# Ordering of the weight-scale preparation chains (QKV and output projection) in a hand-scheduled attention plus FP4 FFN kernel

A Trainium2 kernel in raw Bass, reviewed for correctness before it was run.

## The reference

~~~python
import numpy as np
import jax
import jax.numpy as jnp
def _softmax(x, axis=-1):
    return jax.nn.softmax(x, axis=axis)
def _gelu(x):
    return jax.nn.gelu(x, approximate=True)
def _silu(x):
    return jax.nn.silu(x)
def _sigmoid(x):
    return jax.nn.sigmoid(x)
def _layernorm(x, axis=-1, eps=1e-05):
    m = jnp.mean(x, axis=axis, keepdims=True)
    v = jnp.var(x, axis=axis, keepdims=True)
    return (x - m) / jnp.sqrt(v + eps)
def _scatter_add(tgt, idx, src, axis=0):
    return tgt.at[idx].add(src)
def _segment_sum(src, seg, n):
    return jax.ops.segment_sum(src, seg, n)
kernel_name = 'mk_prb_d1_jaxref_r2_d10c29'
def setup_inputs(seed: int=0):
    np.random.seed(seed)
    _w = jnp.asarray
    def _L0_attn_setup():
        import jax, jax.numpy as jnp
        import numpy as np
        B, S, D, H = (4, 1024, 512, 16)
        HD = D // H
        key = jax.random.key(seed)
        ks = jax.random.split(key, 5)
        s = 1.0 / np.sqrt(D)
        return {'x': jax.random.normal(ks[0], (B, S, D), dtype=jnp.float32), 'W_attn': jax.random.normal(ks[1], (D, 3 * D), dtype=jnp.float32) * s, 'b_attn': jnp.zeros((3 * D,), dtype=jnp.float32), 'W_proj': jax.random.normal(ks[2], (D, D), dtype=jnp.float32) * s, 'b_proj': jnp.zeros((D,), dtype=jnp.float32)}
    _L0_attn_in = _L0_attn_setup()
    def _L0_ffn_setup():
        import jax, jax.numpy as jnp
        import numpy as np
        BLOCK = 16
        _GRID = jnp.array([0.0, 0.5, 1.0, 1.5, 2.0, 3.0, 4.0, 6.0], dtype=jnp.float32)
        _MID = jnp.array([0.25, 0.75, 1.25, 1.75, 2.5, 3.5, 5.0], dtype=jnp.float32)
        def fp4_quant_dequant(x):
            shape = x.shape
            xb = x.reshape(shape[:-1] + (shape[-1] // BLOCK, BLOCK))
            scale = jnp.max(jnp.abs(xb), axis=-1, keepdims=True) / 6.0
            scale = jnp.maximum(scale, jnp.float32(1e-12))
            xn = xb / scale
            idx = jnp.searchsorted(_MID, jnp.abs(xn))
            q = _GRID[idx] * jnp.sign(xn) * scale
            return q.reshape(shape)
        def fp4_linear(x, w):
            xq = fp4_quant_dequant(x)
            wq = fp4_quant_dequant(w)
            return jnp.einsum('bsk,nk->bsn', xq, wq)
        key = jax.random.key(seed)
        k1, k2, k3, k4 = jax.random.split(key, 4)
        H, I = (512, 1408)
        x = jax.random.normal(k1, (4, 2048, H), dtype=jnp.float32)
        w_gate = jax.random.normal(k2, (I, H), dtype=jnp.float32) * 0.02
        w_up = jax.random.normal(k3, (I, H), dtype=jnp.float32) * 0.02
        w_down = jax.random.normal(k4, (H, I), dtype=jnp.float32) * 0.02
        return {'x': x, 'w_gate': w_gate, 'w_up': w_up, 'w_down': w_down}
    _L0_ffn_in = _L0_ffn_setup()
    _d = {'L0_attn_x': _L0_attn_in['x'], 'L0_attn_W_attn': _L0_attn_in['W_attn'], 'L0_attn_b_attn': _L0_attn_in['b_attn'], 'L0_attn_W_proj': _L0_attn_in['W_proj'], 'L0_attn_b_proj': _L0_attn_in['b_proj'], 'L0_ffn_w_gate': _L0_ffn_in['w_gate'], 'L0_ffn_w_up': _L0_ffn_in['w_up'], 'L0_ffn_w_down': _L0_ffn_in['w_down']}
    _x0 = _d['L0_attn_x']
    _d['L0_attn_x'] = jax.random.normal(jax.random.fold_in(jax.random.key(seed), 1), (8, 1024, 512), dtype=_x0.dtype)
    del _x0
    return _d
def reference(L0_attn_x, L0_attn_W_attn, L0_attn_b_attn, L0_attn_W_proj, L0_attn_b_proj, L0_ffn_w_gate, L0_ffn_w_up, L0_ffn_w_down):
    def _L0_attn_ref(x, W_attn, b_attn, W_proj, b_proj):
        import jax, jax.numpy as jnp
        import numpy as np
        B, S, D, H = (4, 1024, 512, 16)
        HD = D // H
        Bx, Sx, Dx = x.shape
        qkv = x @ W_attn + b_attn
        q, k, v = jnp.split(qkv, 3, axis=-1)
        q = q.reshape(Bx, Sx, H, HD).transpose(0, 2, 1, 3)
        k = k.reshape(Bx, Sx, H, HD).transpose(0, 2, 1, 3)
        v = v.reshape(Bx, Sx, H, HD).transpose(0, 2, 1, 3)
        att = jnp.einsum('bhqd,bhkd->bhqk', q, k) * HD ** (-0.5)
        causal = jnp.tril(jnp.ones((Sx, Sx), dtype=bool))
        att = jnp.where(causal[None, None], att, -jnp.inf)
        att = jax.nn.softmax(att, axis=-1)
        y = jnp.einsum('bhqk,bhkd->bhqd', att, v)
        y = y.transpose(0, 2, 1, 3).reshape(Bx, Sx, Dx)
        return y @ W_proj + b_proj
    def _L0_ffn_ref(x, w_gate, w_up, w_down):
        import jax, jax.numpy as jnp
        import numpy as np
        BLOCK = 16
        _GRID = jnp.array([0.0, 0.5, 1.0, 1.5, 2.0, 3.0, 4.0, 6.0], dtype=jnp.float32)
        _MID = jnp.array([0.25, 0.75, 1.25, 1.75, 2.5, 3.5, 5.0], dtype=jnp.float32)
        def fp4_quant_dequant(x):
            shape = x.shape
            xb = x.reshape(shape[:-1] + (shape[-1] // BLOCK, BLOCK))
            scale = jnp.max(jnp.abs(xb), axis=-1, keepdims=True) / 6.0
            scale = jnp.maximum(scale, jnp.float32(1e-12))
            xn = xb / scale
            idx = jnp.searchsorted(_MID, jnp.abs(xn))
            q = _GRID[idx] * jnp.sign(xn) * scale
            return q.reshape(shape)
        def fp4_linear(x, w):
            xq = fp4_quant_dequant(x)
            wq = fp4_quant_dequant(w)
            return jnp.einsum('bsk,nk->bsn', xq, wq)
        gate = fp4_linear(x, w_gate)
        y = fp4_linear(x, w_up)
        h = jax.nn.silu(gate) * y
        return fp4_linear(h, w_down)
    x = L0_attn_x
    xn = _layernorm(x, axis=-1)
    x = x + _L0_attn_ref(xn, L0_attn_W_attn, L0_attn_b_attn, L0_attn_W_proj, L0_attn_b_proj) + _L0_ffn_ref(xn, L0_ffn_w_gate, L0_ffn_w_up, L0_ffn_w_down)
    return x
_drawn_inputs = setup_inputs
def setup_inputs(seed=0):
    import zlib
    import numpy as np
    out = dict(_drawn_inputs(seed))
    spreads = {'L0_attn_b_attn': (0.0, 0.1), 'L0_attn_b_proj': (0.0, 0.1)}
    factors = {}
    for name, (base, spread) in spreads.items():
        noise = np.random.default_rng([zlib.crc32(name.encode()), seed]).standard_normal(out[name].shape)
        drawn = base * np.exp(spread * noise) if base else spread * noise
        out[name] = jnp.asarray(drawn.astype(out[name].dtype))
    for name, factor in factors.items():
        out[name] = (out[name] * factor).astype(out[name].dtype)
    return out
~~~

## The kernel before

This version read memory that it had not written, or went out of bounds:

~~~text
RuntimeError: Attempt to read data for sbuf tensor arena (id: 6) accessed memory that's uninitialized
~~~

Parts that the change does not touch are left out, as marked.

~~~python
from contextlib import ExitStack
import concourse.bass as bass
from concourse import mybir
ALU = mybir.AluOpType
ACT = mybir.ActivationFunctionType
F32 = mybir.dt.float32
F16 = mybir.dt.float16
U32 = mybir.dt.uint32
I32 = mybir.dt.int32
AX_X = mybir.AxisListType.X
AX_XY = mybir.AxisListType.XY
ABSMAX = bass.bass_isa.ReduceOp.absmax
P = 128
D = 512
KC = D // P
S = 1024
NT = S // P
NH = 16
HD = 32
HG = 4
NC = NH // HG
FF = 1408
FB = FF // P
BLK = 16
GW = 352
HALF = 512
EPS = 1e-5
FLOOR = 1e-12
EXPO = 0x7F800000
LN2 = 0.6931471805599453
P_LIFT = 15
X_LIFT = 16.0
M_ROW = 2.0 ** 15
Q_TOP = 2.0 ** 12
W_TOP = 2.0 ** 9
H_TOP = 2.0 ** 10
ROUND = 1.5 * 2.0 ** 22
NUDGE = 1.0 + 2.0 ** -22
NEG = -1.0e30
LATE = {"pe_done": 0.18, "act_done": 0.16, "dve_done": 0.15, "pool_done": 0.1}
# ... lines 41 to 127 left out
):
    NB = x.shape[0]
    NTOK = NB * NT
    NU = NB * NC
    xt = x.rearrange("b (n p) d -> (b n) p d", p=P)
    ot = out.rearrange("b (n p) d -> (b n) p d", p=P)
    part = nc.dram_tensor("part_scratch", [NTOK, P, D], F32, kind="Internal").ap()
    gu_scr = nc.dram_tensor("gu_scratch", [2, 2 * FF, D], F16, kind="Internal").ap()
    wd_scr = nc.dram_tensor("wd_scratch", [2, D, FF], F16, kind="Internal").ap()
    with ExitStack() as ctx:
        handles = {}
        def sem(name):
            handles[name] = ctx.enter_context(nc.semaphore(name))
# ... lines 141 to 146 left out
        arena = ctx.enter_context(nc.sbuf_tensor("arena", [P, 53200], F32))
# ... lines 148 to 164 left out
            if len(shape) == 1:
                return ap
            names = "abcd"[:len(shape)]
            return ap.rearrange(f"p ({' '.join(names)}) -> p {' '.join(names)}",
                                **{k: s for k, s in zip(names[1:], shape[1:])})
        G = room(45056)
        wa = [f16(G + 12288 * i, KC, 3 * D) for i in range(2)]
        xT = f16(G + 24576, 2, KC, S)
        fresh = f16(G + 40960, 2, 2, HALF)
        gu = [f16(G + 22528 * i, KC, 2 * FF) for i in range(2)]
        K = room(49152)
        qs = f16(K, 3, 2, HG, HALF)
        ks = f16(K + 24576, 3, 2, HG, HALF)
        wd = [f16(K + 11264 * i, FB, D) for i in range(2)]
        EARLY = NU % 3
        xqT = f16(K + 24576 + 8192 * EARLY, 2, 2, KC, P)
        hs = f32(K + 24576 + 8192 * EARLY + 4096, 2, 4, FF // BLK)
        h16 = [f16(K + 24576 + 8192 * ((EARLY + 1 + i) % 3), 2 * FF) for i in range(2)]
        V = room(NT * NH * 66 * 2)
        v_ = f16(V, NT, NH, 66)
        hT = f16(V, 2, 2 * FF)
        sg = f32(V + 11264, 2, GW)
        NY = 5
        Y = room(4096 * NY)
        yT = f16(Y, NY, 2, 2, HALF)
        x0 = f32(Y, NT, D)
        E = room(24576)
        pp = [f16(E + 12288 * i, 3, HG, HALF) for i in range(2)]
        wa32 = f32(E, KC, 3 * D)
        hb = f32(E, 2, FF)
        hv = f32(E + 11264, 2, FF)
        NP32 = 3
        F = room(12288)
        p32 = f32(F, NP32, 2, HALF)
        wp32 = f32(F, KC, D)
        brow = f32(F + 8192, 2, P)
        he = f32(F, FF)
        b16 = f16(F, 2, NC, P)
        base = f32(F + 5632, 2, D)
        bias_p = f32(F + 9728, D)
        wp = [f16(room(4096), KC, D) for _ in range(2)]
        NXIN = 4
        xin = f32(room(2048 * NXIN), NXIN, D)
        y32 = f32(room(3072), 3, 8, HD)
        y16 = f16(room(4096), 2, 2, HALF)
        pair16 = f16(room(4096), 2, 2, D)
        ob = f32(room(4096), 2, D)
        qv = f32(room(4096), 2, D)
        qe = f32(room(2048), D)
        ident = f32(room(512), P)
        ident16 = f16(room(256), P)
        mask = f32(room(512), P)
        junk = f16(room(512), 2, P)
        stat = f32(room(NTOK * 8), NTOK, 2)
        rstd = f32(room(NTOK * 4), NTOK)
        bcol = f32(room(48), 12)
        mdiag = f32(room(128), 32)
        mrest = f32(room(256), 2, 32)
        mm = f32(room(64), 16)
        mhl = f16(room(64), 32)
        mrow = f16(room(512), 2, P)
        bnb = f32(room(32), 8)
        lnw = f32(room(48), 3, 4)
        xs = f32(room(1024), 2, 4, D // BLK)
        wacc = f32(room(160), 40)
        amax = f32(room(32), 8)
        gmax = f32(room(32), 8)
        def column():
            return f32(room(4), 1)
        eps, q_scale, q_inv, w_scale, s_scale, p_scale, p_out = (column() for _ in range(7))
        gate_scale, gate_out, up_scale, up_inv, down_scale, down_inv = (column() for _ in range(6))
        h_floor, h_out = column(), column()
        hrow = f32(room(64), 4, 4)
        rsum = f32(room(96), 3, 8)
        banks = [ctx.enter_context(nc.psum_tensor(f"bank{i}", [P, 2, 512], F32)) for i in range(4)]
        sbank, tbank, ybank, fbank = (t[:, :, :] for t in banks)
        got = {}
        def known(*keys):
            if any(k not in got for k in keys):
                return None
            return plan.ready([got[k] for k in keys])
        def latest(*times):
            return None if None in times else max(times, default=0.0)
        def run(chain):
            def resume():
                for wait in chain:
                    return hold(wait)
            def hold(wait):
                when = wait() if callable(wait) else plan.ready([wait])
                if when is None:
                    plan.at(plan.now + 0.25, lambda: hold(wait))
                elif when > plan.now + 1e-9:
                    plan.at(when, (lambda: hold(wait)) if callable(wait) else resume)
                else:
                    resume()
            resume()
        def now():
            return 0.0
        def c_act(n, aps=0):
            return n / 1200 + 0.052 + 0.094 * aps
        def c_dve(n, aps=0):
            return n / 960 + 0.068 + 0.06 * aps
        def c_dve2(n, aps=0):
            return n / 1920 + 0.068 + 0.06 * aps
        def c_tt(n):
            return n * 0.00203 + 0.04
        def c_mm(n):
            return n / 2400 + 0.003
        def constants():
            t = pool.put(lambda e: e.memset(ident, 0.0), cost=0.3)
            got["ident"] = pool.put(lambda e: e.affine_select(
                ident, ident, pattern=[[1, P]], compare_op=ALU.not_equal, fill=1.0, base=0,
                channel_multiplier=-1), t, cost=0.3)
            t = pool.put(lambda e: e.memset(mask, 0.0), cost=0.3)
            got["mask"] = pool.put(lambda e: e.affine_select(
                mask, mask, pattern=[[-1, P]], compare_op=ALU.is_ge, fill=NEG, base=0,
                channel_multiplier=1), t, cost=0.3)
            got["m_row"] = pool.put(lambda e: e.memset(ks[96:98, :, :, :, :], M_ROW), got["mask"], cost=13.0)
            dve.put(lambda e: e.memset(v_[:, :, :, HD:HD + 1], 1.0), cost=0.2)
            dve.put(lambda e: e.memset(mrest, -3.0e38), cost=0.1)
            got["consts"] = dve.put(lambda e: e.memset(eps, EPS), cost=0.1)
            got["ident16"] = dve.put(lambda e: e.tensor_copy(ident16, ident), got["ident"], cost=0.2)
        def pow2(top, scale, inverse, src, *after):
            t = dve.put(lambda e: e.tensor_scalar(inverse.bitcast(U32), src.bitcast(U32), EXPO, None,
                                                  op0=ALU.bitwise_and), *after, cost=0.07)
            t = dve.put(lambda e: e.reciprocal(scale, inverse), t, cost=0.07)
            t = dve.put(lambda e: e.tensor_scalar(scale, scale, top, None, op0=ALU.mult), t, cost=0.07)
            return dve.put(lambda e: e.tensor_scalar(inverse, inverse, 1.0 / top, None, op0=ALU.mult), t, cost=0.07)
        def times(dst, src, by, by2, *after):
            return dve.put(lambda e: e.tensor_scalar(dst, src, by, by2, op0=ALU.mult,
                                                     op1=ALU.bypass if by2 is None else ALU.mult), *after, cost=0.13)
        def two_parts(hi, lo, src, n, *after):
            t = act.put(lambda e: e.activation(hi, src, ACT.Copy), *after, cost=c_act(n))
            yield t
            eng, cost = sooner(n)
            return eng.put(lambda e: e.tensor_tensor(lo, src, hi, op=ALU.subtract), t, *after, cost=cost)
        def sooner(n):
            on_dve = max(dve.clock, plan.now) + c_dve(n) + DVE_SHY < max(pool.clock, plan.now) + c_tt(n)
            return (dve, c_dve(n)) if on_dve else (pool, c_tt(n))
        l_pair = [landing(f"pair_moved{i}") for i in range(2)]
        r_pair = Ring(plan, [[], []])
        fill = Ring(plan, [[], []])
        fillbank = [fbank[:, i, :] for i in range(2)]
        l_wa = [landing(f"wa_landed{k}") for k in range(2 * KC)]
        l_wp = landing("wp_landed")
        l_b = landing("b_landed")
        reg = {}
        def attention_weights():
            wav = w_attn.rearrange("(k p) n -> k p n", p=P)
            here = []
            for k in range(KC):
                for i in range(2):
                    cols = slice(i * 768, (i + 1) * 768)
                    here.append((k, cols, sp.dma(l_wa[2 * k + i], wa32[:, k, cols], wav[k, :, cols], kib=384)))
            bv = b_attn.rearrange("(c p) -> c p", p=P)
            sp.dma(l_b, brow[0:8, 0, :], bv[0:8], kib=4)
            b_here = sp.dma(l_b, brow[0:4, 1, :], bv[8:12], kib=2)
            run(projection_weights())
            for n, (k, cols, t) in enumerate(here):
                yield t
                t = dve.put(lambda e, n=n, k=k, cols=cols: e.tensor_reduce(
                    wacc[:, n:n + 1], wa32[:, k, cols], axis=AX_X, op=ALU.max, apply_absolute_value=True), t,
                    cost=c_dve(768))
            t_acc = t
            yield b_here
            by_channel = ob[0:8, 0, 0:P]
            t = dve.put(lambda e: e.tensor_copy(by_channel.rearrange("c (p h) -> c p h", h=HG),
                                                brow[0:8, 0, :].rearrange("c (h p) -> c p h", h=HG)), b_here, cost=0.2)
            yield t
            f, free = fill.take()
            pe.put(lambda e: e.transpose(fbank[:, f, 0:8], by_channel, ident[0:8, 0:8]), t, b_here, got["ident"], *free,
                   cost=0.1, signal=False)
            tb = pe.put(lambda e: e.transpose(fbank[:, f, 8:12], brow[0:4, 1, :], ident[0:4, 0:4]), cost=0.1)
            tb = dve.put(lambda e: e.tensor_copy(bcol, fbank[:, f, 0:12]), tb, cost=0.1)
            fill.free[f] = [tb]
            dve.put(lambda e: e.tensor_reduce(amax[:, 0:1], wacc[:, 0:2 * KC], axis=AX_X, op=ALU.max), t_acc,
                    cost=0.1)
            t = dve.put(lambda e: e.tensor_reduce(amax[:, 1:2], bcol, axis=AX_X, op=ALU.max,
                                                  apply_absolute_value=True), tb, cost=0.1)
            t = pool.put(lambda e: e.partition_all_reduce(gmax[:, 0:2], amax[:, 0:2], P, ABSMAX), t, got["m_row"],
                         cost=0.4)
            yield t
            t = dve.put(lambda e: e.scalar_tensor_tensor(gmax[:, 0:1], gmax[:, 0:1], float(D), gmax[:, 1:2],
                                                         op0=ALU.mult, op1=ALU.add), t, cost=0.1)
            t = dve.put(lambda e: e.tensor_scalar(gmax[:, 0:1], gmax[:, 0:1], 0.25, None, op0=ALU.max), t, cost=0.1)
            t = pow2(Q_TOP, q_scale, q_inv, gmax[:, 0:1], t)
            t_w = times(w_scale, q_scale, 1.0 / X_LIFT, None, t)
            got["bcol"] = times(bcol, bcol, q_scale, None, t)
            t = times(s_scale, q_inv, q_inv, HD ** -0.5, t)
            def load_scale(e):
                reg["s_scale"] = e.alloc_register("s_scale")
                return e.reg_load(reg["s_scale"], s_scale[0:1, :].bitcast(I32))
            act.put(load_scale, t, signal=False)
            act.put(lambda e: e.preload_act_table_set("natural_log_exp_and_others"), signal=False)
            for g, what in [(0, 1), (0, 0), (1, 1), (1, 0), (0, 2), (1, 2), (2, 1), (2, 0), (3, 1), (3, 0), (2, 2), (3, 2)]:
                col = slice(what * D + g * P, what * D + (g + 1) * P)
                src = wa32[:, :, col]
                hi, lo = (w[:, :, col] for w in wa)
                t = act.put(lambda e, src=src: e.activation(src, src, ACT.Identity, scale=w_scale), t_w, cost=c_act(D, 1))
                if what < 2:
                    src = src.rearrange("p k (h c) -> p k c h", h=HG)
                    hi, lo = (w.rearrange("p k (c h) -> p k c h", h=HG) for w in (hi, lo))
                t = act.put(lambda e, src=src, hi=hi: e.activation(hi, src, ACT.Copy), t, cost=c_act(D))
                yield t
                got["wa", what, g] = dve.put(lambda e, src=src, hi=hi, lo=lo: e.tensor_tensor(lo, src, hi, op=ALU.subtract),
                                             t, cost=c_dve(D))
        def projection_weights():
            here = sp.dma(l_wp, wp32, w_proj.rearrange("(k p) n -> p k n", p=P), kib=1024)
            yield here
            t = dve.put(lambda e: e.tensor_reduce(amax[:, 2:3], wp32, axis=AX_XY, op=ALU.max,
                                                  apply_absolute_value=True), here, cost=c_dve(4 * D))
            t = pool.put(lambda e: e.partition_all_reduce(gmax[:, 2:3], amax[:, 2:3], P, ABSMAX), t, got["m_row"],
                         cost=0.4)
            yield t
            t = dve.put(lambda e: e.tensor_scalar(gmax[:, 2:3], gmax[:, 2:3], 2.0 ** -60, None, op0=ALU.max), t, cost=0.1)
            t_u = pow2(W_TOP, p_scale, p_out, gmax[:, 2:3], t)
            got["p_out"] = times(p_out, p_out, q_inv, None, t_u)
            for k in range(KC):
                th = act.put(lambda e, k=k: e.activation(wp[0][:, k, :], wp32[:, k, :], ACT.Identity, scale=p_scale), t_u,
                             cost=c_act(D, 1))
                yield th
                got["wp"] = dve.put(lambda e, k=k: e.scalar_tensor_tensor(
                    wp[1][:, k, :], wp32[:, k, :], p_scale, wp[0][:, k, :], op0=ALU.mult, op1=ALU.subtract), th,
                    cost=c_dve(D, 1))
        l_xin = [landing(f"xin_landed{i}") for i in range(NXIN)]
        l_x0 = [landing(f"x0_landed{i}") for i in range(4)]
        r_xin = Ring(plan, [[] for _ in range(NXIN)])
        def load_512(src, width=D):
            yield r_xin.ready
            i, free = r_xin.take()
            here = sp.dma(l_xin[i], xin[:, i, 0:width], src, *free, kib=width // 2)
            yield here
            return i, here
        def stats_of(n, src, *after):
            t = dve.put(lambda e: e.bn_stats(bnb[:, 0:6], src), *after, cost=c_dve(D))
            yield t
            return t, dve.put(lambda e: e.bn_aggr(stat[:, n, :], bnb[:, 0:6]), t, cost=0.08)
        def stats(tiles):
            last = []
            for n in tiles:
                i, here = yield from load_512(xt[n])
                read, t = yield from stats_of(n, xin[:, i, :], here, *last)
                r_xin.free[i] = [read]
                if n % 4 == 3:
                    yield t
                    t = yield from inverse_std(n - 3, t)
                last = [t]
        def inverse_std(n0, t):
            var, r = stat[:, n0:n0 + 4, 1], rstd[:, n0:n0 + 4]
            l, a, b = lnw[:, 0, :], lnw[:, 1, :], lnw[:, 2, :]
            t = act.put(lambda e: e.activation(l, var, ACT.Ln, bias=eps), t, got["consts"], cost=0.15)
            t = act.put(lambda e: e.activation(a, l, ACT.Exp, scale=-0.5), t, cost=0.15)
            yield t
            t = dve.put(lambda e: e.tensor_tensor(b, a, a, op=ALU.mult), t, cost=0.07)
            yield t
            t = dve.put(lambda e: e.scalar_tensor_tensor(b, var, EPS, b, op0=ALU.add, op1=ALU.mult), t, cost=0.07)
            yield t
            t = dve.put(lambda e: e.tensor_scalar(b, b, -0.5, 1.5, op0=ALU.mult, op1=ALU.add), t, cost=0.07)
            yield t
            t = dve.put(lambda e: e.scalar_tensor_tensor(r, b, X_LIFT, a, op0=ALU.mult, op1=ALU.mult), t, cost=0.07)
            for n in range(n0, n0 + 4):
                got["rstd", n] = t
            return t
        def normalised(n, tile, *after):
            return dve.put(lambda e: e.tensor_scalar(tile, tile, stat[:, n, 0:1], rstd[:, n:n + 1],
                                                     op0=ALU.subtract, op1=ALU.mult), *after, cost=c_dve2(D, 2))
        def first_sequence():
            here = [sp.dma(l_x0[i], x0[:, 2 * i:2 * i + 2, :], xt[2 * i:2 * i + 2].rearrange("n p d -> p n d"), kib=512)
                    for i in range(4)]
            last = []
            for n in range(NT):
                yield here[n // 2]
                _, t = yield from stats_of(n, x0[:, n, :], here[n // 2], *last)
                if n % 4 == 3:
                    yield t
                    t = yield from inverse_std(n - 3, t)
                    yield t
                    for m in range(n - 3, n + 1):
                        got["xn", m] = normalised(m, x0[:, m, :], t)
                        run(to_xT(m))
                last = [t]
        held = Ring(plan, [[], []])
        def xn_tiles(b):
            for n in range(b * NT, (b + 1) * NT):
                yield lambda: latest(held.ready(), known(("rstd", n)))
                got["held", n], _ = held.take()
                run(xn_tile(n))
                run(to_xT(n))
        def xn_tile(n):
            i, here = yield from load_512(xt[n])
            got["xn slot", n] = i
            got["xn", n] = normalised(n, xin[:, i, :], here, got["rstd", n])
        def xT_free(b):
            return [("qk", b * NC - 1, what, half) for what in range(2) for half in range(2)] + [
                ("v", b - 1, n, 1) for n in range(NT)] if b else []
        def to_xT(n):
            b, m = divmod(n, NT)
            yield lambda: latest(r_pair.ready(), known(("xn", n)))
            j, free = r_pair.take()
            src = xin[:, got["xn slot", n], :] if b else x0[:, n, :]
            t = yield from two_parts(pair16[:, j, 0, :], pair16[:, j, 1, :], src, D, got["xn", n], *free)
            if b:
                r_xin.free[got["xn slot", n]] = [t]
                held.free[got["held", n]] = []
            yield t
            yield lambda: known(*xT_free(b))
            t = sp.dma(l_pair[j], xT[:, :, :, m * P:(m + 1) * P].rearrange("p i k q -> p (i k) q"),
                       pair16[:, j, :, :].rearrange("p i d -> p (i d)"), t, *(got[k] for k in xT_free(b)), transpose=True)
            r_pair.free[j] = [t]
            got["xT", n] = t
        l_fresh = [landing(f"fresh_moved{i}") for i in range(2)]
        r_fresh = Ring(plan, [[], []])
        THREE = ((0, 0), (0, 1), (1, 0))
        def qk(lane, urgency, u, what, half):
            b, g = divmod(u, NC)
            col = what * D + g * P
            bias = bcol[:, what * NC + g:what * NC + g + 1]
            need = [("xT", b * NT + half * 4 + n) for n in range(4)] + [("wa", what, g)]
            st = {}
            def ready():
                return latest(fill.ready(), r_fresh.ready(), known("bcol", *need))
            def products(k):
                after = []
                if k == 0:
                    st["f"], free = fill.take()
                    st["r"], st["moved"] = r_fresh.take()
                    after = free + [got[x] for x in need]
                bank = fillbank[st["f"]]
                for i, j in THREE:
                    t = pe.put(lambda e, i=i, j=j: e.matmul(
                        bank, wa[i][:, k, col:col + P], xT[:, j, k, half * HALF:(half + 1) * HALF],
                        start=k == 0 and i == j, stop=k == KC - 1 and i == 1),
                        *after, signal=k == KC - 1 and i == 1, cost=c_mm(HALF))
                    after = ()
                if k == KC - 1:
                    got["qk", u, what, half] = t
                    run(parts(bank, t))
            def parts(bank, t):
                yield t
                r = st["r"]
                hi, lo = fresh[:, r, 0, :], fresh[:, r, 1, :]
                th = act.put(lambda e: e.activation(hi, bank, ACT.Identity, bias=bias), t, got["bcol"], *st["moved"],
                             cost=c_act(HALF, 1))
                yield th
                t = dve.put(lambda e: e.scalar_tensor_tensor(lo, bank, bias, hi, op0=ALU.add, op1=ALU.subtract), th,
                            cost=c_dve(HALF, 1))
                fill.free[st["f"]] = [t]
                yield t
                old = [("scored", u - 3)] if u > 2 else []
                yield lambda: known(*old)
                dst = ks if what else qs
                for n, i in enumerate((0, 0, 1) if what else (0, 1, 0)):
                    t2 = sp.dma(l_fresh[r], dst[HD * n:HD * n + HD, u % 3, half, :, :], fresh[:, r, i, :], t,
                                *(got[x] for x in old), kib=128)
                r_fresh.free[r] = [t2]
                got["stack", u, what, half] = t2
            for k in range(KC):
                lane.add(urgency, ready if k == 0 else now, lambda k=k: products(k))
        def stacked(u, half):
            return [("stack", u, 0, half)] + [("stack", u, 1, i) for i in range(half + 1)]
        def v_tile(lane, urgency, b, n, pair):
            col = 2 * D + pair * 2 * P
            hi, lo = (v_[:, n, pair * 2 * HG:(pair + 1) * 2 * HG, i:i + HD] for i in (0, HD + 1))
            old = [("weighed", (b - 1) * NC + 2 * pair + 1)] if b > 0 else []
            need = [("xT", b * NT + n), ("wa", 2, 2 * pair), ("wa", 2, 2 * pair + 1)]
            st = {}
            def ready():
                return latest(fill.ready(), known(*need, *old))
            def products(k):
                after = []
                if k == 0:
                    st["f"], free = fill.take()
                    after = free + [got[x] for x in need]
                bank = fillbank[st["f"]][:, 0:2 * P]
                for i, j in THREE:
                    t = pe.put(lambda e, i=i, j=j: e.matmul(
                        bank, xT[:, i, k, n * P:(n + 1) * P], wa[j][:, k, col:col + 2 * P],
                        start=k == 0 and i == j, stop=k == KC - 1 and i == 1),
                        *after, signal=k == KC - 1 and i == 1, cost=c_mm(2 * P))
                    after = ()
                if k == KC - 1:
                    run(parts(bank, t))
            def parts(bank, t):
                yield t
                v = bank.rearrange("p (h c) -> p h c", c=HD)
                th = act.put(lambda e: e.activation(hi, v, ACT.Copy), t, got["consts"], *(got[x] for x in old),
                             cost=c_act(2 * P))
                yield th
                t = dve.put(lambda e: e.tensor_tensor(lo, v, hi, op=ALU.subtract), th, cost=c_dve(2 * P))
                fill.free[st["f"]] = [t]
                got["v", b, n, pair] = t
            for k in range(KC):
                lane.add(urgency, ready if k == 0 else now, lambda k=k: products(k))
        r_s = Ring(plan, [[], []])
        r_junk = Ring(plan, [[], []])
        tiles_max = {}
        def maxima(lane, urgency, u, h, n):
            s = u % 3
            width = (n + 1) * P
            col = (n // 4) * 16 + h * 4 + n % 4
            q = qs[0:96, s, n // 4, h, (n % 4) * P:(n % 4 + 1) * P]
            def ready():
                return latest(r_s.ready(), known(*stacked(u, n // 4)))
            def piece(k0, k1):
                i, free = r_s.take()
# ... lines 570 to 608 left out
        def rows(lane, urgency, u, half):
            s = u % 3
            old = [("scored", u - 3)] if u > 2 else []
            def ready():
                return latest(fill.ready(), known(("mhl", u, half), "ident16", *old))
            def turn():
                f, free = fill.take()
# ... lines 616 to 640 left out
        def step(lane, lane_w, urgency, dur, u, half, kb):
# ... lines 642 to 648 left out
            def ready(p):
                return latest(r_t.ready(), r_p32.ready(), r_pp.ready() if p == 0 else 0.0,
                              known(*stacked(u, half), ("rows", u, half), "m_row"))
            def scores(p):
                if p == 0:
# ... lines 654 to 692 left out
            def w_ready():
                if len(st["low"]) < 2:
                    return None
                return latest(plan.ready(st["low"]), known(("v", b, kb, g // 2), "consts"),
                              *([r.ready() for r in r_y] if kb == 0 else []))
            def weigh():
# ... lines 699 to 766 left out
        def project(lane, urgency, b, n):
            need = [("y", b * NC + g, n // 4) for g in range(NC)] + ["wp", "p_out"]
            st = {}
            def ready():
                return latest(fill.ready(), known(*need))
            def products(k):
                after = []
# ... lines 774 to 788 left out
            def leave(bank, t):
                yield t
                yield r_ob.ready
                o, free = r_ob.take()
                t = act.put(lambda e: e.activation(ob[:, o, :], bank, ACT.Identity, scale=p_out), t, got["p_out"], *free,
                            cost=c_act(D, 1))
                fill.free[st["f"]] = [t]
# ... lines 796 to 829 left out
        def fp4_512(src, ring, slot, t, floor, fold):
# ... lines 831 to 842 left out
            if fold is not None:
                ts = times(s, s, fold[0], None, ts, fold[1])
            yield t
            t = by_block(v, src, r, t, *free)
# ... lines 847 to 856 left out
        NFF = len(ff_parts)
# ... lines 858 to 861 left out
        def ff_scales():
# ... lines 863 to 869 left out
            for w, (i, j) in enumerate(((0, FB), (FB, 2 * FB), (2 * FB, NFF))):
                t = dve.put(lambda e, w=w, i=i, j=j: e.tensor_reduce(amax[:, 4 + w:5 + w], wacc[:, i:j], axis=AX_X,
                                                                     op=ALU.max), t, cost=0.1)
            t = pool.put(lambda e: e.partition_all_reduce(gmax[:, 4:7], amax[:, 4:7], P, ABSMAX), t, cost=0.4)
            yield t
            t = dve.put(lambda e: e.tensor_scalar(gmax[:, 4:7], gmax[:, 4:7], 2.0 ** -40, None, op0=ALU.max), t, cost=0.07)
            t = pow2(W_TOP, gate_scale, gate_out, gmax[:, 4:5], t)
            t = pow2(W_TOP, up_scale, up_inv, gmax[:, 5:6], t)
            t = pow2(W_TOP, down_scale, down_inv, gmax[:, 6:7], t)
            t = times(gate_out, gate_out, 1.0 / X_LIFT, None, t)
            t = times(h_floor, up_scale, FLOOR * X_LIFT, None, t)
            t = times(h_out, up_inv, down_inv, None, t)
            got["ff_scale"] = times(h_out, h_out, 1.0 / (X_LIFT * H_TOP), None, t)
        ff_scale = (gate_scale, up_scale, down_scale)
        def ff_weights(ns):
            for n, u in ns:
                w, row, k0, width = ff_parts[n]
                yield lambda: known("ff_scale", ("begun", u))
                i, here = yield from ff_load(n)
                q, t = yield from fp4_512(xin[:, i, 0:width], r_xin, i, here, FLOOR, (ff_scale[w], got["ff_scale"]))
# ... lines 890 to 906 left out
        def load_gate_up():
            need = [("ff stored", n) for n in range(NFF)] + attended
            yield lambda: known(*need)
            for k in range(KC):
                for i in range(2):
                    got["gu"] = sp.dma(l_gu, gu[i][:, k, :], gu_scr[i][:, k * P:(k + 1) * P], *(got[x] for x in need),
                                       kib=704, transpose=True)
        def load_down():
            need = [("ff stored", n) for n in range(NFF)] + [("scored", NU - 1)]
            yield lambda: known(*need)
            for k in range(FB):
                for i in range(2):
# ... lines 919 to 921 left out
        def x_quant(n):
            yield lambda: known(("rstd", n))
            i, here = yield from load_512(xt[n])
            t = normalised(n, xin[:, i, :], here, got["rstd", n])
# ... lines 926 to 947 left out
        def hidden(lane, urgency, n, ch):
            cols = [slice(i * FF + ch * GW, i * FF + (ch + 1) * GW) for i in range(2)]
            st = {}
            def ready():
                return latest(r_g.ready(), known(("xqT", n), "gu"))
            def products(k):
                after = []
# ... lines 955 to 992 left out
        H_CUT = 640
# ... lines 994 to 997 left out
        def h_quant(n):
# ... lines 999 to 1005 left out
            def divide(f):
                need = [("hb", n, 0), ("hb", n, 1)] if f == 0 else [("hb", n, 2), ("hb", n, 3)]
                yield lambda: known(*need)
                ta[f] = amax_of(a[:, part_[f]], hb[:, h, h_cols[f]], *(got[x] for x in need), *old)
                yield ta[f]
# ... lines 1011 to 1058 left out
            t1 = dve.put(lambda e: e.reciprocal(inv, p), t, cost=0.08)
            got["h back", n] = times(back, p, h_out, None, t)
            yield t1
            got["h scale", n] = times(s, s, inv, H_TOP, t1, t2)
            yield got["h scale", n]
            run(leave(0))
# ... lines 1065 to 1067 left out
        def residual(n):
            yield lambda: latest(r_base.ready(), known("bias_p", ("part", n)))
            b, free = r_base.take()
            t = sp.dma(l_base[b], base[:, b, :], part[n], got["part", n], got["weighed", NU - 1], *free)
# ... lines 1072 to 1081 left out
        def down(lane, urgency, n):
            st = {}
            def ready(k):
                return latest(known(("hT", n, int(k * P >= H_CUT))), latest(r_d.ready(), known("wd")) if k == 0 else 0.0)
            def products(k):
                f = int(k * P >= H_CUT)
# ... lines 1088 to 1104 left out
            def leave(bank, t):
                yield t
                yield lambda: latest(r_ob.ready(), known(("base", n)))
                b = got["base slot", n]
                q, free = r_ob.take()
# ... lines 1110 to 1118 left out
        T = 50.0
        PT = 24.0
        DVE_SHY = 1.0
# ... lines 1122 to 1157 left out
        TB = NU * T
# ... lines 1159 to 1181 left out
        def handover():
            yield lambda: known(("rows", NU - 1, 1))
            yield lambda: None if None in r_s.free else 0.0
            r_g.free[0] = r_s.free[0] + r_s.free[1]
            yield lambda: known(("scored", NU - 1))
            yield lambda: None if None in r_t.free else 0.0
            r_g.free[1] = r_t.free[0]
            yield lambda: known(("weighed", NU - 1))
            old = got["weighed", NU - 1]
            for ring in (r_h, r_hv, r_h16, r_hT, r_sg, r_base):
# ... lines 1192 to 1207 left out
            yield t_b
            got["bias_p"] = dve.put(lambda e: e.scalar_tensor_tensor(bias_p, fillbank[f], p_out, bias_p, op0=ALU.mult,
                                                                     op1=ALU.add), t, t_b, got["p_out"], cost=c_dve(D, 1))
            fill.free[f] = [got["bias_p"]]
            yield lambda: known(*(("part", n) for n in range(NTOK)))
            for i in range(2):
                yield lambda: None if None in r_y[i].free else 0.0
# ... lines 1215 to 1266 left out
_INS = ['L0_attn_x', 'L0_attn_W_attn', 'L0_attn_b_attn', 'L0_attn_W_proj', 'L0_attn_b_proj',
        'L0_ffn_w_gate', 'L0_ffn_w_up', 'L0_ffn_w_down']
def kernel(**inputs):
# ... lines 1270 to 1275 left out
    for name in _INS:
        a = _np.ascontiguousarray(inputs[name])
        arrays[f"in_{name}_dram"] = a
        args.append(nc.dram_tensor(f"in_{name}_dram", a.shape, _mybir.dt.from_np(a.dtype), kind="ExternalInput").ap())
    x = arrays["in_L0_attn_x_dram"]
    args.append(nc.dram_tensor("out_0_dram", x.shape, _mybir.dt.from_np(x.dtype), kind="ExternalOutput").ap())
# ... lines 1282 to 1285 left out
~~~

## The change

The kernel prepares the QKV weights and the output-projection weights in two planner chains that run side by side. Each chain reduces a maximum, turns it into a power-of-two scale and splits the weights into two fp16 parts. The projection's output factor `p_out` also contains the inverse QKV scale `q_inv`, so the token that finishes `q_inv` is now published under `got["q_inv"]`. The projection chain waits for that token before it multiplies, both in the planner and on the engine.

~~~diff
--- before.py
+++ after.py
@@ -346,9 +346,9 @@
             yield t
             t = dve.put(lambda e: e.scalar_tensor_tensor(gmax[:, 0:1], gmax[:, 0:1], float(D), gmax[:, 1:2],
                                                          op0=ALU.mult, op1=ALU.add), t, cost=0.1)
             t = dve.put(lambda e: e.tensor_scalar(gmax[:, 0:1], gmax[:, 0:1], 0.25, None, op0=ALU.max), t, cost=0.1)
-            t = pow2(Q_TOP, q_scale, q_inv, gmax[:, 0:1], t)
+            got["q_inv"] = t = pow2(Q_TOP, q_scale, q_inv, gmax[:, 0:1], t)
             t_w = times(w_scale, q_scale, 1.0 / X_LIFT, None, t)
             got["bcol"] = times(bcol, bcol, q_scale, None, t)
             t = times(s_scale, q_inv, q_inv, HD ** -0.5, t)
             def load_scale(e):
@@ -377,9 +377,10 @@
                          cost=0.4)
             yield t
             t = dve.put(lambda e: e.tensor_scalar(gmax[:, 2:3], gmax[:, 2:3], 2.0 ** -60, None, op0=ALU.max), t, cost=0.1)
             t_u = pow2(W_TOP, p_scale, p_out, gmax[:, 2:3], t)
-            got["p_out"] = times(p_out, p_out, q_inv, None, t_u)
+            yield lambda: known("q_inv")
+            got["p_out"] = times(p_out, p_out, q_inv, None, t_u, got["q_inv"])
             for k in range(KC):
                 th = act.put(lambda e, k=k: e.activation(wp[0][:, k, :], wp32[:, k, :], ACT.Identity, scale=p_scale), t_u,
                              cost=c_act(D, 1))
                 yield th
~~~

## The check

The check is the build for the chip, then a run in the instruction-level simulator with its race detector on. The run must end, and the outputs must be finite and agree with the reference within bounds. The ways it can end:

A. it passes
B. a data race: two accesses to the same memory (SBUF, PSUM or DRAM) that nothing orders, a PSUM bank conflict among them
C. a semaphore race: a wait that different increments can meet, or an increment or clear that is not ordered with a wait and can change what the wait sees
D. deadlock or hang: instructions wait on each other for ever, whether the build finds the cycle, the simulator stops, or the run times out
E. NaN or inf turns up in an output or on the way
F. wrong values: finite, but they differ from the reference by more than the check allows
G. a read of memory that was never written or still holds another tile's data, or an access out of bounds
H. the build refuses the kernel: no space, an operand or instruction that the hardware rules do not allow, or a check of the builder such as low-precision accumulation
I. the chip stops the program with an error

## The review, before the run

**The changed dependency.** `q_inv` is written only by `pow2(Q_TOP, q_scale, q_inv, gmax[:, 0:1], t)` in `attention_weights`. `projection_weights` reads it in `times(p_out, p_out, q_inv, None, t_u, ...)`. The old call waited on `t_u` alone, which covers `p_scale` and `p_out` but not `q_inv`.

Both operations are VectorE work, so the order in which the two chains call `dve.put` decides which runs first. `projection_weights` puts its Pool reduction as soon as `wp32` lands. `attention_weights` puts its own only after `yield b_here`, a DVE copy and `yield t`. DVE carries eight 768-wide reductions at about 0.87 us each, plus the first sequence's statistics. A backlog of about 3 us lets the projection chain go first, and `q_inv` is then unwritten arena memory. That agrees with the reported error.

**Is the token the right one?** `pow2` returns its last operation, `inverse * 1/top`, so `got["q_inv"]` marks the final value and not the masked exponent. No shown line rewrites `q_inv` afterwards. The engine wait matters too: the Trainium skill's "VectorE: DVE Perf Modes" page says the DVE drain does not make a same-engine read-after-write safe.

**Planner wait.** `yield lambda: known("q_inv")` passes a callable. `hold` polls it every 0.25 while it is `None` and resumes once the time is due. After that the key exists, so `got["q_inv"]` cannot raise a KeyError.

**Deadlock.** The QKV chain needs nothing from the projection chain before it sets `q_inv`: it uses columns 0:2 of `amax` and `gmax`, and its own landings. Every token passed to `put` belongs to an instruction already put, so the put order is a topological order and no cycle can form. The change adds no increment and no semaphore.

**Shared scratch.** The projection chain uses `amax[:, 2:3]` and `gmax[:, 2:3]`, disjoint from columns 0:2. `wp32` covers F+0 to 8192 bytes and `brow` covers F+8192 to 9216, so the two loads do not overlap.

**Reuse of F.** `p32` covers all 12288 bytes of F, and the change can delay the reads of `wp32`. The first `p32` write needs `stack` and `rows` tokens, hence `wa` conversion, QK matmuls, copies and DMAs, all after `q_inv`. The projection needs only four ACT and five DVE operations after that point. Its ring's initial state is not visible, which leaves some doubt.

**`p_out` consumers.** `project` requires `"wp", "p_out"` in `known`. `leave` and the `bias_p` operation pass `got["p_out"]` as a wait. A later `p_out` therefore delays them and does not break them.

**`got["wp"]`.** It is set for each `k`, so it exists after `k=0`. `project` also needs four finished `y` groups, which come much later. This looseness was there before the change.

**Early PSUM use.** The bias transposes write `fbank[:, f, 0:12]`, and the copy reads exactly 12 columns. `fill.free[f] = [tb]` then releases the slot.

**Layout.** The visible rooms sum to about 211.5 KB against 53200 * 4 = 212800 bytes. The aliases fit: `gu` fills the 45056 bytes of G exactly, and `hs` ends 6912 bytes into its 8192-byte slot.

**Numerics.** The formula is unchanged. `p_out` now reliably includes the finished `q_inv`, a power of two, so the product is exact. The lower limits of 0.25 and 2^-60 keep both reciprocals finite.

**Least trusted.** The old run stopped early in set-up, so that run says nothing about the later phases. A second unwritten read would give the same message, because the whole arena is one tensor. `v_` column 65 is not written by any shown line, though the hi, ones and lo parts need only columns 0 to 64. The handover aliases in G, K, V, E and F depend partly on lines not shown. The small shift in schedule could also expose a missing wait there.

Chances: A 0.67, B 0.09, C 0.02, D 0.03, E 0.02, F 0.06, G 0.09, H 0.01, I 0.01.

Forecast: A

## The result

The version passed the check.

## Why

**What the two runs decide.** The version before stopped with "Attempt to read data for sbuf tensor arena (id: 6) accessed memory that's uninitialized". The version after passes. The change only makes the projection chain wait for `q_inv`, so that missing order was the fault. The message names the whole arena and no offset; the diff supplies the rest.

**Writer and reader of `q_inv`.** `pow2(Q_TOP, q_scale, q_inv, ...)` in `attention_weights` writes it on VectorE. The `p_out` multiply in `projection_weights`, also on VectorE, reads it. Before, that multiply waited on `t_u`, which comes from the `p_scale` and `p_out` operations and promises nothing about `q_inv`.

**Why the order could go wrong.** Both Pool reductions wait on `got["m_row"]`, a memset planned at 13.0. They follow it on the same engine, so the chain that puts its reduction first also resumes first. The projection chain has one DVE reduction before that point. The QKV chain has eight 768-wide reductions and a copy with its own `yield t` before it puts its Pool reduction; the transposes, the PSUM copy and two small reductions are put after that yield and delay only the start. Resuming first, the projection chain would put its multiply ahead of the `q_inv` operations. The exact put times cannot be counted from the code shown.

**What the change does.** It gives order twice.
- `yield lambda: known("q_inv")` holds the generator until the token exists and is due, so the multiply is put after the writers.
- `times(..., t_u, got["q_inv"])` hands the same token to the instruction as a wait.

The token is the return value of `pow2`, its last operation, so it stands for the finished inverse.

**Small slips that would break it (not run).**
- The token without the yield would look up a key that may not exist yet and raise a KeyError during planning.
- The yield without the token would leave the `p_out` multiply with no wait of its own naming `q_inv`, though the `w_scale` multiply, put before it on VectorE, waits on the same token. Whether `put` adds one by itself is not shown.
- Publishing the token of the first step of `pow2` would name the masked exponent but not the `1.0 / top` factor; here the wait of the `w_scale` multiply, put before on VectorE, would still cover it. Without such an earlier wait the multiply could take a value 2^12 times too large.

**No cycle.** Everything the QKV chain needs before `q_inv` comes from its own loads, `got["ident"]`, `got["m_row"]`, the fill ring and columns 0:2 of `amax` and `gmax`. The projection chain uses column 2:3. The new wait points one way only.

**Later use.** `project` lists `"wp", "p_out"` in `need`, and `leave` and `bias_p` take `got["p_out"]` as a wait, so a later `p_out` delays them safely. The new yield also stands before the loop that splits `wp32`, so those reads of F move later. The first `p32` write needs `stack` and `rows` tokens, which need weights split with `w_scale`, itself computed after `q_inv`. The pass shows no clash in this schedule.

**Not settled.** No run has only one of the two added waits, so no run shows their separate need. The failing run stopped at its first bad read, so it says nothing about later phases; the passing run covers those for one planned schedule.

## On a chip

The pass is not a run on silicon, and the lowering of `put` is not shown. The Trainium skill's "VectorE: DVE Perf Modes" page reports stale same-engine reads of a `[P,1]` scalar operand when no semaphore stands between two consecutive DVE operations, and that one DVE operation in between removed them. `q_inv` is such an operand, but after the change the `w_scale`, `bcol` and `s_scale` multiplies are put between its last write and the `p_out` multiply, so the measured case is not exactly this one. Nothing shown is a run on a chip.

## The review in hindsight

The forecast was right. The deciding step was to set the old wait list (`t_u` alone) against the operands of the multiply and find `q_inv` uncovered. It then checked that the published token is the last operation of `pow2` and that nothing upstream of it depends on the projection chain.

One step was loose: "A backlog of about 3 us lets the projection chain go first". No count for that figure is shown. The mechanism was sound: the DVE backlog sets when the QKV copy ends, and so when that chain puts its Pool reduction. What the step left out is the line `got["m_row"] = pool.put(..., cost=13.0)`: both reductions queue behind it on Pool, so the order of the two Pool puts decides which chain resumes first. The conclusion does not depend on this.

The remaining doubt about the handover aliases and the schedule shift was fair, given how many of those lines are left out; the pass closed it for this schedule.

## What to carry to other kernels

When two planner chains run side by side and one reads a value the other writes, list every operand of the reading instruction and match each to a token in its wait list or to a wait already put before it on its engine; a token from the reader's own chain that can be put before the other chain's writes is no promise about them. In a planner that looks tokens up by key, the repair has two sides: hold the chain until the key exists, and pass the token to the instruction. For two VectorE operations, being on the same engine does not replace the wait: the Trainium skill's "VectorE: DVE Perf Modes" page gives measured stale reads between consecutive DVE operations without one.
